# A change to a kernel

A Trainium2 kernel in raw Bass. Each change is traced through the code before it is run; then its result is given, and at the end why.

## The inputs

From the reference program:

~~~python
kernel_name = 'mk_gnn_preln_d2_gnn_r16_14cde9'
~~~

The reference program's inputs, by name, type and shape:

~~~text
x: float32 [3125, 256]
src: int32 [103125]
dst: int32 [103125]
edge_type_16: int32 [103125]
L0_gnn_W1: float32 [256, 256]
L0_gnn_b1: float32 [256]
L0_gnn_W2: float32 [256, 256]
L0_gnn_b2: float32 [256]
L0_gnn_W3: float32 [256, 256]
L0_gnn_b3: float32 [256]
L1_gnn_relvectors: float32 [16, 256]
L1_gnn_w_ih: float32 [768, 256]
L1_gnn_w_hh: float32 [768, 256]
L1_gnn_b_ih: float32 [768]
L1_gnn_b_hh: float32 [768]
~~~

## The kernel

This version passes the check below. Parts that the changes do not touch are left out, as marked.

~~~python
from contextlib import ExitStack
import concourse.bass as bass
from concourse import mybir
ALU = mybir.AluOpType
ACT = mybir.ActivationFunctionType
AX_X = mybir.AxisListType.X
F32, F16, I32 = mybir.dt.float32, mybir.dt.float16, mybir.dt.int32
RMAX = bass.bass_isa.ReduceOp.max
P = 128
EPS = 1e-5
BANK = 512
QUARTERS = 4
# ... lines 13 to 32 left out
BLOCK = 32
class Count:
    def __init__(self, sem, by=1):
        self.sem, self.by, self.n = sem, by, 0
# ... lines 37 to 42 left out
def program(nc, x, src, dst, rel, convs, relvec, w_ih_t, w_hh_t, b_ih, b_hh, x1_dram, table_dram, mixed_dram, second_dram, h_dram, out):
# ... lines 44 to 66 left out
    SP, PE, DVE, ACTE, POOL = nc.sync, nc.tensor, nc.vector, nc.scalar, nc.gpsimd
    def rows(t):
        return P if t < T - 1 else TAIL
    with ExitStack() as ctx:
        def sb(name, shape, dt):
            return ctx.enter_context(nc.sbuf_tensor(name, shape, dt))
        def sem(name):
            return ctx.enter_context(nc.semaphore(name))
        count = sb("count", [P, T, CW], F16)
# ... lines 76 to 158 left out
        def piece(of, n, dt=F16):
            size = n if dt == F16 else 2 * n
            words = of[:, at_piece[0]:at_piece[0] + size]
# ... lines 162 to 188 left out
        NEAR, FAR = 3, 4
# ... lines 190 to 265 left out
        def load_rows(engine, row, of, got):
            engine.dma_start(row[:, 0:Q - 1, :], of[0:whole * SUPER].rearrange("(q p e) -> p q e", p=P, e=SUPER)).then_inc(got, 16)
            engine.wait_ge(pads_set, PADS)
            for r0, r1 in ((0, rest // 16 * 16), (rest // 16 * 16, rest)):
                engine.dma_start(row[r0:r1, Q - 1, :], of[(whole + r0) * SUPER:(whole + r1) * SUPER].rearrange("(p e) -> p e", e=SUPER)).then_inc(got, 16)
            engine.dma_start(row[rest:rest + 1, Q - 1, 0:LEFT], of[FULL * SUPER:E].rearrange("(p e) -> p e", p=1)).then_inc(got, 16)
# ... lines 272 to 286 left out
        def prepare_pool():
            POOL.wait_ge(ident_zeroed, 1)
            POOL.affine_select(out=ident[:, :], in_=ident[:, :], compare_op=ALU.not_equal, fill=1.0,
                               base=0, pattern=[[-1, P]], channel_multiplier=1).then_inc(ident_made, 1)
            POOL.iota(iota_i[:, :], pattern=[[1, IOTA], [0, 2]], base=0, channel_multiplier=0).then_inc(iotas_made, 1)
            POOL.iota(steps_w, pattern=[[0, Q], [1, WINDOW]], base=0, channel_multiplier=0).then_inc(iotas_made, 1)
# ... lines 293 to 323 left out
        def prepare_dve():
# ... lines 325 to 356 left out
            DVE.tensor_tensor(chain[0:1, 0:NS - 1], start_f[0:1, 1:NS], start_f[0:1, 0:NS - 1], ALU.subtract).then_inc(*dve_seq.up())
# ... lines 358 to 401 left out
            DVE.tensor_tensor(origin_steps, origin[:, :, 1:QUARTERS], origin[:, :, 0:QUARTERS - 1], ALU.subtract).then_inc(*dve_seq.up())
            DVE.tensor_tensor(gap_after, next_row, origin[:, :, QUARTERS - 1], ALU.subtract).then_inc(*dve_seq.up())
# ... lines 404 to 406 left out
            DVE.tensor_tensor(key_r.rearrange("p q (j e) -> p (q j) e", e=P), by_quarter,
                              origins.unsqueeze(2).to_broadcast([P, Q * QUARTERS, P]), ALU.subtract).then_inc(keys_made, 1)
# ... lines 409 to 429 left out
            DVE.tensor_tensor(broken_rows[:, 0, :, :], row_max, origin, ALU.subtract).then_inc(*dve_seq.up())
            DVE.tensor_tensor(broken_rows[:, 1, :, :], origin, row_min, ALU.subtract).then_inc(*dve_seq.up())
            DVE.tensor_tensor(broken_rows[:, 2, :, :], row_max, next_row.unsqueeze(2).to_broadcast([P, Q, QUARTERS]),
                              ALU.subtract).then_inc(*dve_seq.up())
            DVE.wait_ge(*dve_seq.now)
            DVE.tensor_scalar(broken_gaps, gap_after, float(SPAN), None, ALU.is_gt).then_inc(*dve_seq.up())
            DVE.tensor_tensor(broken_rows, broken_rows, limits.unsqueeze(2).to_broadcast([P, 3, Q, QUARTERS]), ALU.subtract).then_inc(*dve_seq.up())
# ... lines 437 to 506 left out
        def x_sums_dve(first, end):
            DVE.wait_ge(x_stats, end)
            DVE.scalar_tensor_tensor(out=moments[:, first:end, 0], in0=x_raw[:, first:end, 1], scalar=-1.0, in1=x_raw[:, first:end, 4],
                                     op0=ALU.mult, op1=ALU.subtract).then_inc(x_summed, 1)
        def x_variance_dve():
            DVE.wait_ge(x_stats, T)
            half = D // 2
            DVE.tensor_tensor(newt[:, 0, :], x_raw[:, :, 1], x_raw[:, :, 4], ALU.subtract).then_inc(*dve_seq.up())
# ... lines 515 to 544 left out
        STATE_LOADS = P // BLOCK
        def loads_of(order, i):
            return h_in[i % 2], 16 * STATE_LOADS * sum(1 if rows(order[n]) == P else HALVES for n in range(i % 2, i + 1, 2))
        def state_load_sp(order, i):
            t = order[i]
            of = state_rows(t).rearrange("(b c f j n) -> j c f b n", c=BLOCK, f=HALVES, n=BLOCK, j=STATE_LOADS)
            for j in range(STATE_LOADS):
                to = h_t[i % 2][j * BLOCK:(j + 1) * BLOCK, :, :].rearrange("c f (b n) -> c f b n", n=BLOCK)[:, :, 0:blocks(t), :]
                for f in [slice(0, HALVES)] if rows(t) == P else [slice(f, f + 1) for f in range(HALVES)]:
                    SP.dma_start(to[:, f, :, :], of[j][:, f, :, :]).then_inc(h_in[i % 2], 16)
# ... lines 555 to 560 left out
        def gru_weights_sp():
            for of, rz, n in ((w_ih_t, w_ih_rz, w_ih_n), (w_hh_t, w_hh_rz, w_hh_n)):
                halves = of.rearrange("(f p) g -> p f g", p=P)
# ... lines 564 to 677 left out
            DVE.tensor_tensor(v, ni[0:m, :], v, ALU.add).then_inc(n_sum, 1)
            DVE.tensor_tensor(h, h, rz_gate[0:m, D:2 * D], ALU.mult).then_inc(z_used, 1)
            DVE.wait_ge(z_used, i + 1)
            DVE.tensor_tensor(h, h, x1_tile[slot][0:m, :], ALU.add).then_inc(*dve_seq.up())
            DVE.wait_ge(new_n, i + 1)
            DVE.wait_ge(shared, i + 1)
            DVE.tensor_tensor(v, v, new_share[k][0:m, :], ALU.mult).then_inc(*dve_seq.up())
            DVE.wait_ge(*dve_seq.now)
            DVE.tensor_tensor(h, h, v, ALU.add).then_inc(result, 1)
        for engine in (SP, PE, DVE, ACTE, POOL):
            engine.wait_ge(verdict_in, 1)
        verdict_reg = nc.values_load(verdict_i[0:1, 0:1], min_val=0, max_val=(3 * Q * QUARTERS + Q) * P + 3 + SETTLES)
        (win_done, win_written, counts_done, hist_due, degrees_done, factors_ready,
         table_high, table_ready, tile_looped, chunk_looped) = (sem(n) for n in (
             "win_done", "win_written", "counts_done", "hist_due", "degrees_done",
             "factors_ready", "table_high", "table_ready", "tile_looped", "chunk_looped"))
        w_nodes_in, bias1_in, small_in = [sem(f"w_nodes_in{i}") for i in range(2)], sem("bias1_in"), sem("small_in")
        rel_counted, rel_out, rel_placed = (sem(n) for n in ("rel_counted", "rel_out", "rel_placed"))
        rel_stored = [sem(f"rel_stored{k}") for k in range(REL_STAGES)]
        chapter_in = [sem(f"chapter_in{k}") for k in range(2)]
        x_turned, x_turned_out, x_weighted, tail_cleared = (sem(n) for n in ("x_turned", "x_turned_out", "x_weighted", "tail_cleared"))
        x_centred = [sem(f"x_centred{i}") for i in range(2)]
        ranks_counted, counts_out, columns_read = sem("ranks_counted"), sem("counts_out"), sem("columns_read")
        tail_zeroed, tail_doubled, low_moved, rel_rows_free = (sem(n) for n in ("tail_zeroed", "tail_doubled", "low_moved", "rel_rows_free"))
        early_stored = [sem(f"early_stored{k}") for k in range(2)]
        RELOADS = [(first, min(first + 6, EARLY)) for first in range(0, EARLY, 6)]
        nodes_in = [sem(f"nodes_in{g}") for g in range(len(RELOADS))]
        abs_made, abs_summed, small_maxed, small_reduced, scales_ready = (sem(n) for n in (
            "abs_made", "abs_summed", "small_maxed", "small_reduced", "scales_ready"))
        sums_done, sums_out, conv_done, conv_read, node_scaled, node_high, node_ready = (sem(n) for n in (
            "sums_done", "sums_out", "conv_done", "conv_read", "node_scaled", "node_high", "node_ready"))
        pair_mixed, pair_high, pair_ready, far_stored = (sem(n) for n in ("pair_mixed", "pair_high", "pair_ready", "far_stored"))
        far_in = [sem(f"far_in{c}") for c in range(FAR)]
# ... lines 711 to 717 stand in the diff
        x_again = [sem(f"x_again{k}") for k in range(XS)]
        x1_out = [sem(f"x1_out{k}") for k in range(XS)]
        chunks = [0, NC - 1, *range(1, NC - 1)]
        tiles_of = {c: list(range(c * CHUNK // P, min((c + 1) * CHUNK // P, T))) for c in range(NC)}
        order = [t for c in chunks for t in tiles_of[c]]
        place = {t: i for i, t in enumerate(order)}
        done_before = [sum(len(tiles_of[c]) for c in chunks[:i]) for i in range(NC + 1)]
        SCALE_STEPS = 6
        SUMS_AT = 6
        CENTRE_AT = 6
        TURN_AT = 8
        COUNTS_AT = 23
        COLUMNS_AT = 7
        COLUMNS_OUT_AT = 22
        LATER_TURNS = 8
        VARIANCE_AT = T + 1
        ROOT_AT = 16
        NODES_AT = WINDOW
        LOW_AT = NODES_AT + 1
        HIGH_AT = LOW_AT + 2 * Q
        HIST_AT = 32
        WEIGHT_AT = 36
        SCALE_AT = 37
        DEGREE_AT = 41
        WEIGH_AT = 36
        FACTORS_AT = 43
        AHEAD_ACT = 2
        LOW_PART_AT = WEIGH_AT + BATCH * BEATS + 2
        OUT_AT, OUT_ACT_AT, OUT_LOW_AT = 5, 3, 12
        def rows_for(beat):
            return (beat // BEATS + 1) // BATCH
        def pair_of(beat):
            return beat // (BATCH * BEATS)
# ... lines 751 to 787 left out
        def build_pe():
            PE.wait_ge(keys_out, 5)
            for s in range(NS):
# ... lines 791 to 793 left out
                if s in WORDS_AT:
                    offset_words.extend(load_offsets(1 + WORDS_AT.index(s)))
# ... lines 796 to 939 left out
        def beside_dve(beat):
# ... lines 941 to 995 left out
            if 0 <= t < T:
                m = rows(t)
                DVE.wait_ge(table_high, t + 1)
                DVE.scalar_tensor_tensor(out=node_a[0:m, t, 1, :], in0=weighed(t)[0:m, :], scalar=newt[0:m, 0, t:t + 1], in1=node_a[0:m, t, 0, :],
                                         op0=ALU.mult, op1=ALU.subtract).then_inc(table_ready, 1)
# ... lines 1001 to 1061 left out
        def out_low_dve(u):
            m, k = rows(u), u % 2
            DVE.wait_ge(node_high, u + 1)
            DVE.tensor_tensor(out_table(u)[0:m, 1, :], shaped[k][0:m, :], out_table(u)[0:m, 0, :], ALU.subtract).then_inc(node_ready, 1)
# ... lines 1066 to 1188 left out
        def sums_pe(h, nodes, c, f, tail_rows, sources, first, last, ready_at, between):
# ... lines 1190 to 1193 left out
            for n, t in enumerate(sources):
# ... lines 1195 to 1198 left out
                if k == DOUBLED and ready_at is not None:
                    PE.wait_ge(tail_doubled, 32)
                    PE.wait_ge(low_moved, 32)
                    PE.wait_ge(rel_rows_free, 1)
# ... lines 1203 to 1221 left out
            for f in range(HALVES):
                done = PE.matmul(ps[0:m, b, 0:D], sums[f][:, at_col:at_col + m], weight[i % 2][:, f, :], start=(f == 0),
                                 stop=(f == HALVES - 1))
            done.then_inc(conv_done, 1)
        def first_ready(t):
            return (nodes_in[t // 6], 16) if t < EARLY else (node_ready, t + 1)
        def nothing(n):
            pass
        def layers_pe():
            PE.wait_ge(win_written, NS)
            PE.wait_ge(chunk_looped, 1)
            for u in range(EARLY, T):
                m = rows(u)
                PE.wait_ge(conv_read, u - OUT_SLOTS + 1)
                for t in range(T):
                    last = PE.matmul(out_slot(u)[0:m, :], count[:, t, u * P:u * P + m], node_a[:, t, :, :].rearrange("p a d -> p (a d)"),
                                     start=(t == 0), stop=(t == T - 1))
                last.then_inc(conv_done, 1)
            def last_convs(n):
                if n == CONVS_AT:
                    half_convs_pe(PAIRS_OUT[-1], 1)
            for i, c in enumerate(PLAIN):
                for f in range(HALVES):
                    h, ready_at = HALVES * i + f, None if i or f else first_ready
                    sources = range(T - 1) if ready_at is None else [t for t in order if t != T - 1]
                    sums_pe(h, node_b, c, f, REL_ROW, with_tail(h, REL_ROW, sources), True, True, ready_at, nothing)
                    if f == 0 and i:
                        convs_pe(1, 0, i - 1)
            for p in PAIRS_OUT:
                second_sums_pe(p)
            for i, c in enumerate(chunks):
                if i == 0:
                    PE.wait_ge(*second_taken_at(PAIRS_OUT[-1], "c21"))
# ... lines 1255 to 1261 stand in the diff
                    if f == 0:
                        convs_pe(2, H_THIRD, i - 1)
            PE.wait_ge(rel_placed, NS)
            paired_sums_pe(0, paired_sums_first_pe)
            for p in range(1, 3):
                paired_sums_pe(p, paired_sums_next_pe)
            for n in range(gru_before(2), T):
                gru_pe(n)
        def convs_pe(layer, h0, i):
            c = chunks[i]
            PE.wait_ge(sums_out, h0 + HALVES * (i + 1))
            PE.wait_ge(w_in[layer], 16)
            for t in tiles_of[c]:
                conv_pe(layer * T + place[t], layer, t, t * P - c * CHUNK, [agg[:, f, :] for f in range(HALVES)])
        gru_order = [*range(0, 8), T - 1, *range(8, T - 1)]
        first_sum, rest_sum = far_stage.rearrange("p c a d -> p (c a d)").bitcast(F32), pair_b[:, 0:2, :]
        block_sums = [(agg[:, 0, :], agg[:, 1, :], *(weight[f].rearrange("p f d -> p (f d)") for f in range(2))),
                      tuple(block_sums_b)]
        BLOCK_22, BLOCK_11, BLOCK_12, BLOCK_21 = range(4)
        def gru_before(p):
            return 8 * p + 1 if p else 0
        def columns_of(p, half):
            return slice(p * FREED + half * CHUNK, p * FREED + (half + 1) * CHUNK)
        def block(p, half, odd):
            return count[:, odd:T - 1:2, columns_of(p, half)]
        T1, B11, B21, B22, T2, T3, T4 = range(NEAR + FAR)
        OF_BLOCK = {T1: (1, 0), B11: (0, 0), B21: (0, 1), B22: (0, 1), T2: (1, 0), T3: (1, 0), T4: (1, 1)}
        PRODUCTS = [(T1, B11, B21, T4, T2, B22, T3), (B11, T1, B21, T2, B22, T4, T3)]
        BLOCKS_OUT = ("t1", "c11", "t2", "c12", "t3", "c21", "c22")
        STEPS = ("s2", "s4", "s3")
# ... lines 1292 to 1299 stand in the diff
        PARTS, PART_PAIRS = 4, PAIRED // 4
        PART_TILES = 2 * PART_PAIRS
        PARTS_AT, HIGHS_AT = 10, (4, 16)
        def tiles_a(first):
            return node_a[:, first:first + PART_TILES, :, :].rearrange("p t a d -> p (t a d)")
        def slot(first):
            return tiles_a(first).rearrange("p (i a d) -> p i a d", a=2, d=P)
        def second_place(p, which):
            if p == 1:
                return slot(SLOT_P if which in (T1, T2) else SLOT_Q)
            if which in (T1, T2):
                return slot(SLOT_P)
            f = 1 if which == T4 else 0
            return node_b[:, 0:T - 1:2, :, f * P:(f + 1) * P]
        def second_table(p, which, i, part):
            if which in (B11, B21, B22):
                odd, f = int(which != B11), int(which == B22)
                return node_b[:, 2 * i + odd, part, f * P:(f + 1) * P]
            return second_place(p, which)[:, i, part, :]
        SECOND_IN = {(1, T1): (nodes_in[0], 32), (1, T2): (nodes_in[0], 48), (2, T1): (nodes_in[0], 64), (2, T2): (nodes_in[0], 80),
                     (1, T4): (nodes_in[1], 32), (1, T3): (nodes_in[1], 48), (2, T4): (nodes_in[2], 48), (2, T3): (nodes_in[3], 48)}
        PART_ORDER = (T1, T3, T4, T2)
        part_sums = tiles_a(PARTS_AT).bitcast(F32).rearrange("p (c n) -> p c n", c=4)
        part_f16 = [tiles_a(first).rearrange("p (c i a d) -> p c i a d", c=4, a=2, d=P) for first in HIGHS_AT]
        def second_product_at(p, which):
            return product_done, 7 * (p - 1) + SECOND_PRODUCTS.index(which) + 1
        def second_taken_at(p, which):
            return first_out, 3 * (p - 1) + TAKEN.index(which) + 1
        def second_added_at(p, which):
            return block_out, 6 * (p - 1) + ADDED.index(which) + 1
        def second_step_at(which, p):
            return step_made, SECOND_STEPS.index((which, p)) + 1
        SECOND_BANK = {T1: 0, T4: 0, B21: 1, B22: 1, B11: 2, T2: 2, T3: 2}
        TAIL_SUMS = 3
# ... lines 1334 to 1346 left out
        def second_sums_pe(p):
            PE.wait_ge(*SECOND_IN[p, T1])
            PE.wait_ge(*second_step_at("s1", p))
# ... lines 1350 to 1368 left out
            PE.wait_ge(*second_step_at("s2", p))
# ... lines 1370 to 1372 left out
            PE.wait_ge(*second_step_at("s4", p))
            second_product_pe(p, B22, True, (1, 0)).then_inc(product_done, 1)
            PE.wait_ge(*SECOND_IN[p, T3])
            PE.wait_ge(*second_step_at("s3", p))
            PE.wait_ge(*second_added_at(p, "c12"))
            second_product_pe(p, T3, False, None).then_inc(product_done, 1)
# ... lines 1379 to 1385 left out
        def parts_dve(b):
            tiles = slice(b * PART_TILES, (b + 1) * PART_TILES)
            if b:
                DVE.wait_ge(parts_low, b)
# ... lines 1390 to 1394 left out
            for odd in range(2):
                of = node_b[:, tiles.start + odd:tiles.stop:2, :, :].rearrange("p i a (f d) -> p i a f d", f=HALVES)
                to = part_sums[:, 2 * odd:2 * odd + 2, :].rearrange("p f (i d) -> p i f d", i=PART_PAIRS)
                DVE.tensor_tensor(to, of[:, :, 0, :, :], of[:, :, 1, :, :], ALU.add).then_inc(*dve_seq.up())
            b11, b12, b21, b22 = (part_sums[:, c, :] for c in range(4))
            DVE.wait_ge(*dve_seq.now)
            DVE.tensor_tensor(b11, b12, b11, ALU.subtract).then_inc(*dve_seq.up())
            DVE.tensor_tensor(b12, b12, b22, ALU.subtract).then_inc(*dve_seq.up())
            DVE.wait_ge(*dve_seq.now)
            DVE.tensor_tensor(b22, b22, b11, ALU.subtract).then_inc(*dve_seq.up())
            DVE.wait_ge(*dve_seq.now)
            DVE.tensor_tensor(b21, b21, b22, ALU.subtract).then_inc(pair_mixed, 1)
        def part_stored_at(b):
            return early_stored[b % 2], 16 * (len(range(b % 2, EARLY, 2)) + b // 2 + 1)
        def parts_rows(b, part):
            return part_f16[b % 2][:, :, :, part, :].rearrange("p c i d -> p (c i) d")
        def parts_low_dve(b):
            DVE.wait_ge(pair_high, b + 1)
            DVE.tensor_tensor(parts_rows(b, 1), part_sums.rearrange("p c (i d) -> p (c i) d", d=P), parts_rows(b, 0), ALU.subtract).then_inc(parts_low, 1)
        def parts_high_act(b):
            ACTE.wait_ge(pair_mixed, b + 1)
            if b >= 2:
                ACTE.wait_ge(*part_stored_at(b - 2))
            ACTE.activation(parts_rows(b, 0), part_sums.rearrange("p c (i d) -> p (c i) d", d=P), ACT.Copy).then_inc(pair_high, 1)
        def parts_store_act(b):
            ACTE.wait_ge(parts_low, b + 1)
            size = PART_PAIRS * 2 * P
            ACTE.dma_start(second_dram[:, :, b * size:(b + 1) * size].rearrange("c p n -> p c n"),
                           part_f16[b % 2].rearrange("p c i a d -> p c (i a d)")).then_inc(early_stored[b % 2], 16)
        def second_load_act(p, which):
            to = second_place(p, which)
            of = second_dram[PART_ORDER.index(which), :, :].rearrange("p (i a d) -> p i a d", a=2, d=P)
            if (p, which) in ((2, T4), (2, T3)):
                for part in range(2):
                    ACTE.dma_start(to[:, :, part, :], of[:, :, part, :]).then_inc(SECOND_IN[p, which][0], 16)
            else:
                ACTE.dma_start(to, of).then_inc(SECOND_IN[p, which][0], 16)
        def second_take_act(p, which):
            to, of = {"t1": (second_22, T1), "c11": (second_11, B21), "c21": (second_21, T4)}[which]
            ACTE.wait_ge(*second_product_at(p, of))
            if which == "c11":
                ACTE.wait_ge(conv_done, T + done_before[chunks.index(2 * p - 1 if p == 1 else 2 * p - 2) + 1])
            elif p == 1:
                ACTE.wait_ge(conv_read, T)
            else:
                ACTE.wait_ge(conv_done, T + done_before[chunks.index(2 * p - 1) + 1])
# ... lines 1441 to 1448 stand in the diff
                DVE.wait_ge(tile_looped, EARLY)
                DVE.wait_ge(*dve_seq.now)
            else:
                DVE.wait_ge(*second_product_at(p, {"s2": T1, "s4": B21, "s3": T2}.get(which, T3)))
# ... lines 1453 to 1458 stand in the diff
                                     "c21": (second_21, SECOND_BANK[T3], second_21, T3), "c22": (second_22, SECOND_BANK[T3], second_22, T3)}[which]
            DVE.wait_ge(*second_product_at(p, after))
            DVE.wait_ge(*second_taken_at(p, {"c11": "c11", "c21": "c21"}.get(which, "t1")))
            if which == "c12":
                DVE.wait_ge(conv_done, T + done_before[chunks.index(2 * p - 1 if p == 1 else 2 * p - 2) + 1])
            if which in ("tail", "b22", "c22"):
                DVE.wait_ge(*second_added_at(p, {"tail": "c12", "b22": "c12", "c22": "tail"}[which]))
            DVE.scalar_tensor_tensor(out=to, in0=ps[:, bank, :], scalar=scales[:, 3:4], in1=plus,
                                     op0=ALU.mult, op1=ALU.add).then_inc(block_out, 1)
        def product_at(p, which):
            if which == "last":
                return last_done, p + 1
            return product_done, 14 + 7 * p + PRODUCTS[p > 0].index(which) + 1
# ... lines 1472 to 1478 stand in the diff
            if which in (T2, T3):
                return 7
            return {B11: 3, B21: 0, T4: 3 if p else 2}[which]
        def table_of(which, i, part):
            return near[:, which, i, part, :] if which < NEAR else far[:, which - NEAR, i, part, :]
        def product_pe(p, which, pairs_of, start, after):
            half, odd = OF_BLOCK[which]
            for n, i in enumerate(pairs_of):
                for part in range(2):
                    done = PE.matmul(ps[:, bank_of(p, which), :], table_of(which, i, part), count[:, 2 * i + odd, columns_of(p, half)],
                                     start=(start and n == 0 and part == 0), stop=False, skip_group_check=True)
                after(n)
            return done
        def tail_pe(p, which, f, half):
            rows_of = slice(0, REL_ROW + R)
            for part in range(2):
                done = PE.matmul(ps[:, bank_of(p, which), :], node_b[rows_of, T - 1, part, f * P:(f + 1) * P],
                                 count[rows_of, T - 1, columns_of(p, half)], start=False, stop=(part == 1), skip_group_check=True)
            return done
        def rest_pe():
            cols = slice((T - 1) * P, N)
            for f, whole in enumerate(((B11, B21), (B11, T1, B22))):
                to = ps[:, 4, f * P:f * P + TAIL]
                for which in whole:
                    for i in range(PAIRED):
                        for part in range(2):
                            PE.matmul(to, table_of(which, i, part), count[:, 2 * i + (which in (B21, B22)), cols],
                                      start=(which == B11 and i == 0 and part == 0), stop=False, skip_group_check=True)
                for part in range(2):
                    done = PE.matmul(to, node_b[0:REL_ROW + R, T - 1, part, f * P:(f + 1) * P], count[0:REL_ROW + R, T - 1, cols],
                                     start=False, stop=(part == 1), skip_group_check=True)
            done.then_inc(rest_done, 1)
        def paired_sums_pe(p, sums_of):
# ... lines 1512 to 1514 left out
        def last_tail_pe(p):
            PE.wait_ge(*block_out_at(p, "t3"))
            tail_pe(p, T3, 1, 1).then_inc(last_done, 1)
        def paired_sums_first_pe(p):
# ... lines 1519 to 1543 left out
            PE.wait_ge(*step_at(p, "s2"))
            product_pe(p, T2, range(PAIRED), True, nothing).then_inc(product_done, 1)
            PE.wait_ge(*block_out_at(p, "t1"))
            PE.wait_ge(*step_at(p, "s4"))
            product_pe(p, B22, range(PAIRED), False, nothing)
            tail_pe(p, B22, 1, 0).then_inc(product_done, 1)
            PE.wait_ge(far_in[T3 - NEAR], 16)
            PE.wait_ge(*block_out_at(p, "t2"))
            PE.wait_ge(*step_at(p, "s3"))
            product_pe(p, T3, range(PAIRED), False, nothing).then_inc(product_done, 1)
        def paired_sums_next_pe(p):
# ... lines 1555 to 1568 left out
            PE.wait_ge(*step_at(p, "s2"))
# ... lines 1570 to 1572 left out
            PE.wait_ge(*step_at(p, "s4"))
# ... lines 1574 to 1583 left out
            PE.wait_ge(*step_at(p, "s3"))
            product_pe(p, T3, every, False, nothing).then_inc(product_done, 1)
# ... lines 1586 to 1601 left out
        def first_sums_dve(p):
            DVE.wait_ge(*dve_seq.now)
            x = block(p, 1, 0)
            DVE.tensor_tensor(x, x, block(p, 1, 1), ALU.add).then_inc(first_summed, 1)
        def step_dve(p, which):
            to, of, after = {"s2": (block(p, 1, 0), block(p, 0, 0), T1), "s4": (block(p, 0, 1), block(p, 1, 0), B21),
                             "s3": (block(p, 1, 0), block(p, 1, 1), T2)}[which]
            DVE.wait_ge(*product_at(p, after))
            DVE.wait_ge(first_summed, p + 1)
            if which != "s2":
                DVE.wait_ge(*step_at(p, STEPS[STEPS.index(which) - 1]))
            DVE.tensor_tensor(to, to, of, ALU.subtract).then_inc(step_made, 1)
        def block_dve(p, which):
            blocks_of = block_sums[p % 2]
            to, of, plus, after = {"t1": (BLOCK_22, T1, first_sum, T1), "c11": (BLOCK_11, B21, first_sum, B21),
                                   "t2": (BLOCK_12, T2, first_sum, T2), "c12": (BLOCK_12, B22, blocks_of[BLOCK_12], B22),
                                   "t3": (BLOCK_21, T3, first_sum, T3), "c21": (BLOCK_21, T4, blocks_of[BLOCK_21], T4),
                                   "c22": (BLOCK_22, T3, blocks_of[BLOCK_22], "last")}[which]
# ... lines 1620 to 1623 left out
            DVE.scalar_tensor_tensor(out=blocks_of[to], in0=ps[:, bank_of(p, of), :], scalar=scales[:, 5:6], in1=plus,
# ... lines 1625 to 1628 left out
        def relu_tiles_dve(layer, tiles, first, nodes_next):
            for n, t in enumerate([*tiles, None]):
# ... lines 1631 to 1640 left out
                if n:
                    DVE.wait_ge(node_high, j + 1)
                    DVE.tensor_tensor(nodes_next[0:mb, before, 1, :], scaled[kb][0:mb, :], nodes_next[0:mb, before, 0, :],
                                      ALU.subtract).then_inc(node_ready, 1)
                if t is not None:
                    DVE.wait_ge(conv_read, first + n + 1)
                    if first + n >= 2:
                        DVE.wait_ge(node_ready, first + n - 1)
                    DVE.tensor_scalar(scaled[k][0:m, :], work[k][0:m, :], 0.0, dscale[0:m, t:t + 1],
                                      ALU.max, ALU.mult).then_inc(node_scaled, 1)
        def layers_dve():
            for u in range(EARLY, T):
                out_bias_dve(u)
                if u == EARLY:
                    DVE.memset(node_b[:, T - 1, :, :], 0.0).then_inc(tail_zeroed, 1)
                if u > EARLY:
                    out_low_dve(u - 1)
            out_low_dve(T - 1)
            DVE.wait_ge(node_scaled, T)
            node_factor_dve(1)
            DVE.wait_ge(biases_in, 32)
            def relu_chunk(c):
                relu_tiles_dve(1, tiles_of[c], T + done_before[chunks.index(c)], node_a)
            for b in range(2):
                parts_dve(b)
                second_step_dve("s1", b + 1)
                parts_low_dve(b)
            parts_dve(2)
            parts_low_dve(2)
            relu_chunk(PLAIN[0])
            parts_dve(3)
            parts_low_dve(3)
            relu_chunk(PLAIN[1])
            for p in PAIRS_OUT:
# ... lines 1675 to 1686 stand in the diff
                second_add_dve(p, "b22")
                second_add_dve(p, "c21")
                second_add_dve(p, "c22")
                relu_chunk(2 * p)
            relu_chunk(2 * PAIRS_OUT[-1] + 1)
# ... lines 1692 to 1703 stand in the diff
                norm_dve(i, c)
            last = tiles_of[chunks[-1]]
            step_dve(0, "s2")
            block_dve(0, "t1")
            block_dve(0, "c11")
            step_dve(0, "s4")
            for t in last[:2]:
                state_dve(t)
            block_dve(0, "t2")
            step_dve(0, "s3")
            block_dve(0, "c12")
            for t in last[2:]:
                state_dve(t)
            for k in range(XS):
                DVE.wait_ge(x1_out[k], 16 * len(range(k, T, XS)))
            for which in ("t3", "c21", "c22"):
                block_dve(0, which)
            loops_dve(NC - 1, chunks[-1])
            for p in range(1, 3):
                n = gru_before(p - 1)
                step_dve(p, "s2")
                block_dve(p, "t1")
                block_dve(p, "c11")
                step_dve(p, "s4")
                gru_tile_dve(gru_order, n)
                block_dve(p, "t2")
                step_dve(p, "s3")
                gru_tile_dve(gru_order, n + 1)
                block_dve(p, "c12")
                for g in range(n + 2, n + 6):
                    gru_tile_dve(gru_order, g)
                block_dve(p, "t3")
                block_dve(p, "c21")
                for g in range(n + 6, gru_before(p) - 1):
                    gru_tile_dve(gru_order, g)
                block_dve(p, "c22")
                gru_tile_dve(gru_order, gru_before(p) - 1)
            for n in range(gru_before(2), T):
                gru_tile_dve(gru_order, n)
        def loops_dve(i, c):
            DVE.wait_ge(sums_done, H_THIRD + HALVES * (i + 1))
            loops(ALU.subtract, tiles_of[c][0], tiles_of[c][-1] + 1).then_inc(chunk_looped, 1)
            if c % 2:
                DVE.wait_ge(chunk_looped, 2 + i)
                first_sums_dve(c // 2)
        def state_dve(t):
            n, m = place[t], blocks(t) * BLOCK
            if n >= 2:
                DVE.wait_ge(*stores_of(order, n - 2))
            for f in range(HALVES):
                done = DVE.transpose(h_blocks[n % 2][0:m, f * P:(f + 1) * P], shaped_tile(t)[0:m, f, :])
            done.then_inc(state_turned, 1)
        def shaped_tile(t):
            if t == T - 1:
                return pair_a[:, 4:6, :]
            return pairs[t // 2 % 2][:, 2:4, :] if t % 2 else pairs[t // 2 % 2][:, 1:8:6, :]
        def pair_mix_dve(i):
            pair = pairs[i % 2]
            DVE.wait_ge(x1_shaped, place[2 * i + 1] + 1)
            DVE.tensor_tensor(pair[:, 0:6:5, :], pair[:, 7, :].unsqueeze(1).to_broadcast([P, 2, P]), pair[:, 1:4:2, :], ALU.subtract).then_inc(*dve_seq.up())
            DVE.wait_ge(*dve_seq.now)
            DVE.tensor_tensor(pair[:, 4, :], pair[:, 3, :], pair[:, 0, :], ALU.subtract).then_inc(*dve_seq.up())
            DVE.wait_ge(*dve_seq.now)
            DVE.tensor_tensor(pair[:, 6, :], pair[:, 2, :], pair[:, 4, :], ALU.subtract).then_inc(pair_mixed, 1)
        def pair_low_dve(i):
            pair, to = pairs[i % 2], far_of(i)
            DVE.wait_ge(pair_high, PARTS + 2 * i + 1)
            DVE.tensor_tensor(near[:, :, i, 1, :], pair[:, 0:NEAR, :], near[:, :, i, 0, :], ALU.subtract).then_inc(pair_ready, 1)
            DVE.wait_ge(pair_high, PARTS + 2 * i + 2)
            DVE.tensor_tensor(to[:, :, 1, :], pair[:, NEAR:NEAR + FAR, :], to[:, :, 0, :], ALU.subtract).then_inc(pair_ready, 1)
        def far_of(i):
            return far_stage if i < EARLY_PAIRS else far[:, :, i, :, :]
        def norm_dve(nth, c):
            tiles = tiles_of[c]
            cols = slice(tiles[0], tiles[-1] + 1)
            for t in tiles:
                n = place[t]
# ... lines 1781 to 1803 left out
            if c == NC - 1:
                m = rows(T - 1)
                DVE.wait_ge(node_high, 2 * T + 1)
                DVE.tensor_tensor(node_b[0:m, T - 1, 1, :], scaled[0][0:m, :], node_b[0:m, T - 1, 0, :], ALU.subtract).then_inc(node_ready, 1)
                state_dve(T - 1)
                return
            of = [t // 2 for t in tiles[::2]]
            for i in of:
                pair_mix_dve(i)
            for i in of:
# ... lines 1814 to 1824 left out
        def layers_act():
# ... lines 1826 to 1854 left out
            for p in PAIRS_OUT:
# ... lines 1856 to 1859 left out
                if p == 2:
                    ACTE.wait_ge(*second_product_at(p, B11))
                    second_load_act(p, T3)
                second_take_act(p, "c21")
                if p == 1:
                    second_load_act(p, T3)
                    ACTE.wait_ge(*second_product_at(p, T2))
                    second_load_act(p + 1, T1)
                highs(2 * p)
            highs(2 * PAIRS_OUT[-1] + 1)
# ... lines 1870 to 1904 left out
        def norm_act(c, between):
# ... lines 1906 to 1908 left out
            ACTE.wait_ge(norm_ready, chunks.index(c) + 1)
# ... lines 1910 to 1918 left out
            of = [t // 2 for t in tiles[::2]]
            for i in of:
# ... lines 1921 to 1927 left out
            for i in of:
# ... lines 1929 to 1936 left out
                if between and i == of[0]:
                    between()
        def layers_sp():
            SP.wait_ge(conv_done, T)
            SP.wait_ge(*second_product_at(PAIRS_OUT[-1], T3))
# ... lines 1942 to 1957 left out
            for c in chunks:
                if c == chunks[-1]:
                    SP.wait_ge(sums_done, H_THIRD + HALVES * NC)
                    SP.wait_ge(far_stored, 16 * EARLY_PAIRS)
                    for which in (T4, T2, B22, T3):
# ... lines 1963 to 1978 left out
            SP.wait_ge(*step_at(0, "s3"))
# ... lines 1980 to 1989 left out
                state_load_sp(gru_order, i)
            SP.wait_ge(*product_at(0, T3))
            gru_biases_sp()
            gru_load_sp(gru_order, 2)
            for i in (T - 2, T - 1):
                SP.wait_ge(*stores_of(order, i))
            for n in range(T):
                gru_tile_sp(gru_order, n, True)
            gru_end_sp()
        def fast_pool():
            for t in range(1, T, 2):
                m = rows(t)
                POOL.wait_ge(x_summed, min(t // 6, XG) + 1)
                POOL.tensor_scalar(h1[0:m, t, :], h1[0:m, t, :], 2.0, moments[0:m, t, 0:1], ALU.mult, ALU.add).then_inc(x_centred[1], 1)
            POOL.wait_ge(small_maxed, 2)
            POOL.partition_all_reduce(fours[:, 2:5], bounds[:, 4:7], P, RMAX).then_inc(small_reduced, 1)
            POOL.wait_ge(ident16_made, 1)
            for u in range(EARLY):
                POOL.wait_ge(win_written, settled(u))
                loops(ALU.add, u, u + 1, POOL).then_inc(tile_looped, 1)
            POOL.wait_ge(win_written, NS)
            for s in range(NS):
                chapter, at_place = divmod(s, CHAPTER * GROUP)
                if at_place == 0:
                    POOL.wait_ge(chapter_in[chapter % 2], 16 * ((GROUP + 1) * (chapter // 2 + 1) + (chapter == CHAPTERS - 1)))
                if at_place % LOADS == 0:
                    n = min(LOADS, NS - s)
                    start_of = nc.values_load_multi_w_load_instructions(
                        chapter_starts[:, chapter % 2, at_place:at_place + n], engines=[mybir.EngineType.Pool], min_val=0, max_val=N - 1,
                        skip_runtime_bounds_check_because="the verdict above: every start is a destination, 0 to N - 1")[1]
                if s:
                    POOL.wait_ge(rel_placed, s)
                to = count[rel_rows, T - 1, bass.ds(start_of[at_place % LOADS], WINDOW)]
# ... lines 2023 to 2028 stand in the diff
            build_pe()
            layers_pe()
            build_dve()
            layers_dve()
            build_act()
            layers_act()
            build_sp()
            layers_sp()
            fast_pool()
        for c, n in zip(counts_of_both, counted):
            c.n = n
        at[0] = PIECES * CW
        node_iota = early(N)
        hot = early(N)
        sums = early(HALVES * N).rearrange("p (f n) -> p f n", f=HALVES)
        message, relation_row = early(D), early(D)
        source_id, target_id, relation_id = (early(1, I32) for _ in range(3))
        ones_g, zeros_g = early(P), early(BANK)
        node_iota_i = hot.bitcast(I32)
        a32, b32 = (n.bitcast(F32).rearrange("p (t d) -> p t d", t=T) for n in (flat_a, flat_b))
        idle_here = iter((win_done, win_written, counts_done, hist_due, degrees_done, factors_ready, table_high, table_ready, tile_looped,
                          chunk_looped, rel_counted, rel_out, rel_placed, x_turned, x_turned_out, x_weighted, tail_cleared, ranks_counted))
        def idle_sem(name):
            return next(idle_here)
        pe_seq = Count(idle_sem("pe_seq"))
        source_here, target_here, relation_here, hot_here, block_done, numbered = (
            idle_sem(n) for n in ("source_here", "target_here", "relation_here", "hot_here", "block_done", "numbered"))
        message_here = [Count(idle_sem(f"message_here{i}"), 16) for i in range(4)]
        row_here = Count(idle_sem("row_here"), 16)
        table_out, w_again_in = Count(idle_sem("table_out"), 16), idle_sem("w_again_in")
        x_again_in = [Count(idle_sem(f"x_again_in{k}"), 16) for k in range(2)]
        x1_stored = [Count(idle_sem(f"x1_stored{k}"), 16) for k in range(2)]
        EDGE_BLOCKS, EDGES_LEFT = E // P, E % P
# ... lines 2062 to 2078 left out
        def block_pool(k, layer, table, relations):
            if table is not None:
                POOL.wait_ge(source_here, 16)
                POOL.sem_inc(source_here, -16)
                POOL.indirect_dma_start(out=message[0:k, :], out_offset=None, in_=table,
                                        in_offset=bass.IndirectOffsetOnAxis(ap=source_id[0:k, 0:1], axis=0)).then_inc(message_here[layer].sem, 16)
            if relations:
                POOL.wait_ge(relation_here, 16)
                POOL.sem_inc(relation_here, -16)
                POOL.indirect_dma_start(out=relation_row[0:k, :], out_offset=None, in_=relvec,
# ... lines 2089 to 2108 left out
        def each_edge_block(f, layer=None, table=None, relations=False):
            def block(k, nth, ids):
                block_sp(k, ids, table, relations)
                block_dve(k)
                block_pool(k, layer, table, relations)
                block_pe(k, nth, f, layer, table, relations)
            with nc.Fori(0, EDGE_BLOCKS) as i:
                block(P, i, lambda v: v[0:EDGE_BLOCKS * P].rearrange("(b p) -> b p", p=P)[bass.ds(i, 1), :].rearrange("b p -> p b"))
            if EDGES_LEFT:
                block(EDGES_LEFT, EDGE_BLOCKS, lambda v: v[EDGE_BLOCKS * P:E].rearrange("(p b) -> p b", b=1))
# ... lines 2119 to 2123 left out
        def sum_all(layer, nodes, with_loops, relations):
# ... lines 2125 to 2128 left out
            POOL.wait_ge(*table_out.now)
# ... lines 2130 to 2189 left out
        def norm_relu_act(t, to, of):
            m = rows(t)
            settle(ACTE)
            ACTE.activation(to[0:m, t, :], of, ACT.Relu, bias=negmr[0:m, t:t + 1], scale=rstd[0:m, t:t + 1]).then_inc(*act_seq.up())
        with nc.Else():
# ... lines 2195 to 2207 left out
            for engine in (POOL, DVE, PE):
# ... lines 2209 to 2212 left out
            POOL.iota(node_iota_i, pattern=[[1, N]], base=0, channel_multiplier=0).then_inc(numbered, 1)
# ... lines 2214 to 2291 left out
~~~

## The check

Each version is built for the chip and then run in the instruction-level simulator with its race detector on. The run must end, and the outputs must be finite and agree with the reference within bounds. A version can fail by a data race, a semaphore race, a deadlock, NaN or inf, wrong values, a read of memory that it has not written, or a refusal by the build. The simulator fills memory that was never written with NaN and refuses most reads of bytes that still belong to an earlier tile.

## Change 1, to the kernel above

~~~diff
--- before.py
+++ after.py
@@ -711,7 +711,7 @@
         first_summed, product_done, last_done, rest_done, rest_out, first_out, block_out, step_made = (sem(n) for n in (
             "first_summed", "product_done", "last_done", "rest_done", "rest_out", "first_out", "block_out", "step_made"))
         rel_cleared, rel_again, rel_high, rel_table = (sem(n) for n in ("rel_cleared", "rel_again", "rel_high", "rel_table"))
-        parts_low = sem("parts_low")
+        parts_low, restored = sem("parts_low"), sem("restored")
         x1_added, norm_ready, x1_shaped = sem("x1_added"), sem("norm_ready"), sem("x1_shaped")
         x_tile = [xt[0][:, :], xt[1][:, :], weight[1][:, 0, :], weight[1][:, 1, :]]
         XS = len(x_tile)
@@ -1255,7 +1255,7 @@
                     first_sums_pe(H_THIRD, node_a, DOUBLED, lambda t: (node_ready, T + place[t] + 1), last_convs)
                     continue
                 if c // 2 in PAIRS_OUT:
-                    PE.wait_ge(*second_step_at("a21" if c % 2 else "a12", c // 2))
+                    PE.wait_ge(*restored_at("a21" if c % 2 else "a12", c // 2))
                 for f in range(HALVES):
                     h = H_THIRD + HALVES * i + f
                     sums_pe(h, node_a, c, f, DOUBLED, with_tail(h, DOUBLED, range(T - 1)), True, True, None, nothing)
@@ -1292,8 +1292,8 @@
         PLAIN, PAIRS_OUT = chunks[:3], (1, 2)
         SECOND_PRODUCTS = (T1, B21, B11, T4, T2, B22, T3)
         TAKEN, ADDED = ("t1", "c11", "c21"), ("c11", "c12", "tail", "b22", "c21", "c22")
-        SECOND_STEPS = [("s1", 1), ("s1", 2), ("s2", 1), ("s4", 1), ("s3", 1), ("s2", 2), ("s4", 2), ("y", 1), ("a12", 1), ("a21", 1),
-                        ("s3", 2), ("y", 2), ("a12", 2), ("a21", 2)]
+        SECOND_STEPS = [("s1", 1), ("s1", 2), ("s2", 1), ("s4", 1), ("s3", 1), ("s2", 2), ("s4", 2), ("s3", 2)]
+        RESTORED = ("y", "a12", "a21")
         second_11, second_12 = agg[:, 0, :], agg[:, 1, :]
         second_21, second_22 = xt_both[:, :, :].rearrange("p a d -> p (a d)"), weight[0].rearrange("p f d -> p (f d)")
         SLOT_P, SLOT_Q = 18, 12
@@ -1441,8 +1441,7 @@
             ACTE.activation(to, ps[:, SECOND_BANK[of], :], ACT.Copy, scale=scales[:, 3:4]).then_inc(first_out, 1)
         def second_step_dve(which, p):
             a11, y, x, a22 = block(p, 0, 0), block(p, 0, 1), block(p, 1, 0), block(p, 1, 1)
-            to, of, op = {"s1": (x, a22, ALU.add), "s2": (x, a11, ALU.subtract), "s4": (y, x, ALU.subtract), "s3": (x, a22, ALU.subtract),
-                          "y": (y, x, ALU.add), "a12": (y, a22, ALU.add), "a21": (x, a11, ALU.add)}[which]
+            to, of, op = {"s1": (x, a22, ALU.add), "s2": (x, a11, ALU.subtract), "s4": (y, x, ALU.subtract), "s3": (x, a22, ALU.subtract)}[which]
             n = SECOND_STEPS.index((which, p))
             if which == "s1":
                 DVE.wait_ge(conv_done, T)
@@ -1453,6 +1452,19 @@
             if n:
                 DVE.wait_ge(step_made, n)
             DVE.tensor_tensor(to, to, of, op).then_inc(step_made, 1)
+        def restored_at(which, p):
+            return restored, 3 * (p - 1) + RESTORED.index(which) + 1
+        def restore_pool(p):
+            a11, y, x, a22 = block(p, 0, 0), block(p, 0, 1), block(p, 1, 0), block(p, 1, 1)
+            POOL.wait_ge(rel_rows_free, 1)
+            if p > 1:
+                POOL.wait_ge(*restored_at("a21", p - 1))
+            POOL.wait_ge(*second_product_at(p, T3))
+            POOL.tensor_tensor(y, y, x, ALU.add).then_inc(restored, 1)
+            POOL.wait_ge(*restored_at("y", p))
+            POOL.tensor_tensor(y, y, a22, ALU.add).then_inc(restored, 1)
+            POOL.wait_ge(*restored_at("a12", p))
+            POOL.tensor_tensor(x, x, a11, ALU.add).then_inc(restored, 1)
         def second_add_dve(p, which):
             to, bank, plus, after = {"c11": (second_11, SECOND_BANK[B11], second_11, B11), "c12": (second_12, SECOND_BANK[T2], second_22, T2),
                                      "tail": (second_22, TAIL_SUMS, second_22, T4), "b22": (second_12, SECOND_BANK[B22], second_12, B22),
@@ -1472,7 +1484,7 @@
         def block_out_at(p, which):
             return block_out, 12 + 7 * p + BLOCKS_OUT.index(which) + 1
         def step_at(p, which):
-            return step_made, 14 + 3 * p + STEPS.index(which) + 1
+            return step_made, 8 + 3 * p + STEPS.index(which) + 1
         def bank_of(p, which):
             if which in (T1, B22):
                 return 1
@@ -1675,12 +1687,7 @@
                 second_step_dve("s2", p)
                 relu_chunk(PLAIN[2] if p == 1 else 2 * p - 1)
                 second_step_dve("s4", p)
-                if p == 2:
-                    second_step_dve("y", 1)
                 second_add_dve(p, "c11")
-                if p == 2:
-                    second_step_dve("a12", 1)
-                    second_step_dve("a21", 1)
                 second_add_dve(p, "c12")
                 second_step_dve("s3", p)
                 second_add_dve(p, "tail")
@@ -1692,12 +1699,9 @@
             relation = slice(REL_ROW, REL_ROW + R)
             DVE.wait_ge(conv_done, 2 * T)
             DVE.memset(node_b[:, T - 1, :, :], 0.0).then_inc(rel_cleared, 1)
-            second_step_dve("y", 2)
             DVE.wait_ge(rel_high, 1)
             DVE.scalar_tensor_tensor(out=node_b[relation, T - 1, 1, :], in0=xt[0][relation, :], scalar=scales[relation, 2:3],
                                      in1=node_b[relation, T - 1, 0, :], op0=ALU.mult, op1=ALU.subtract).then_inc(rel_table, 1)
-            second_step_dve("a12", 2)
-            second_step_dve("a21", 2)
             for i, c in enumerate(chunks):
                 if i + 1 < NC:
                     loops_dve(i, c)
@@ -2023,6 +2027,8 @@
                 POOL.tensor_tensor(to, to, chapter_counts[chapter % 2][:, at_place // GROUP, at_place % GROUP, :], ALU.add).then_inc(rel_placed, 1)
             POOL.wait_ge(rel_placed, NS)
             POOL.memset(node_a[rel_rows, T - 1, 0, :], 0.0).then_inc(rel_rows_free, 1)
+            for p in PAIRS_OUT:
+                restore_pool(p)
         counts_of_both = (dve_seq, act_seq, root_due, root_done)
         counted = [c.n for c in counts_of_both]
         with nc.If(verdict_reg == 0):
~~~

### Trace

1. Hunks in order.
- 711: adds semaphore `restored`.
- 1255: in the third layer PE waits `restored_at("a21" if c % 2 else "a12", c // 2)` instead of a `step_made` value.
- 1292: `SECOND_STEPS` shrinks from 14 entries to 8; `RESTORED` names y, a12, a21.
- 1441: DVE step table loses the three restore steps.
- 1453: adds `restored_at` and `restore_pool`, with Pool writing `count` blocks y and x.
- 1472: `step_at` base goes from 14 to 8.
- 1675 and 1692: six DVE calls are removed.
- 2023: Pool runs `restore_pool(1)` and `restore_pool(2)` after the `rel_rows_free` memset.

2. Arithmetic. After s1, s2, s4, s3: x = a21+a22-a11-a22 = a21-a11, and y = a12-(a21+a22-a11). Pool's y+x gives a12-a22, then +a22 gives a12, and x+a11 gives a21. This matches the removed DVE formulas in the same order. Each Pool instruction waits for the preceding `restored` value, so the cores are also ordered through completion. The values are right if nothing interferes.

3. Operand legality. `POOL.tensor_tensor` acts on SBUF fp16 `count`, with no PSUM operand. The pool queue already adds into `count` in place for `rel_placed`. The shared port with DVE blocks one engine for a time, which the Trainium skill's SBUF page describes as a lock, not a fault. This closes.

4. Step counts. DVE issue order is s1(1), s1(2), s2(1), s4(1), s3(1), s2(2), s4(2), s3(2), giving indices 0 to 7. Each call waits `step_made >= n` with its own index, and the order in the `PAIRS_OUT` loop agrees. After s3(2) the value is 8. `step_at(0,"s2")` = 8+0+0+1 = 9, the first paired step; `step_at(2,"s3")` = 8+6+2+1 = 17. The waits in `second_sums_pe` use names; the printed ones are s1, s2, s4, s3, which survive. The left-out ones are not visible.

5. Does Pool start too early on y and x? `POOL.wait_ge(*second_product_at(p, T3))` is 7 for p=1 and 14 for p=2. PE issues B22 (the reader of y) before T3 (the reader of x), and matmuls complete in order. PE waited `second_step_at("s3", p)` before T3, so DVE's s3 and s4 writes are behind the same chain. The entry side is ordered.

6. Deadlock? `restore_pool(1)` needs `rel_rows_free`, which Pool itself raises, and T3(1), which needs nothing from `restored`. PE first waits on `restored` at the fourth third-layer chunk. The printed chain has no cycle. Pool values run 1, 2, 3 for p=1 and 4, 5, 6 for p=2, all increments from one engine in waited order, so the waits are not ambiguous.

7. Removed waits. DVE's y(1) used to wait for T3(1) before `second_add_dve(2, "c11")`. That add still waits for product B11's neighbour B21 of p=2 and taken c11, whose ACT side waits on `conv_done`. The y(2) wait on T3(2) is repeated by c22(2), which has `after` = T3. These close.

8. Exit side, reading of restored blocks. The chunks are [0, NC-1, 1, 2, 3, 4, 5], since `PLAIN` is three chunks and two pairs follow. For c=2 PE waits `restored >= 2`, which covers y of pair 1, meaning the odd tiles of chunk 2's columns. The even tiles of these columns, a11, were never altered. For c=3 it waits 3; for c=4, 5; for c=5, 6. PE reads correct data.

9. Exit side, later writers of the same blocks. What does DVE do after PE's chunk? `loops_dve(i, c)` waits `sums_done >= H_THIRD + HALVES*(i+1)` and then runs `loops(ALU.subtract, tiles_of[c][0], ...)`, which takes the self loops off `count` at the diagonal of the chunk's tiles. The body of `loops` is left out, but its arguments are the tiles and its operations add and subtract the self loops.
- First trip c=0, then the last chunk, then c=1: pair 0 or tail columns, not touched by Pool's restore.
- c=2, i=3: with 512-column chunks, the tiles are 8 to 11 and the columns 1024 to 1535. Diagonals of tiles 9 and 11 lie in y, of tiles 8 and 10 in a11 = `block(1, 0, 0)` = `count[:, 0:T-1:2, ...]`.
- Pool's third instruction for pair 1 is `POOL.tensor_tensor(x, x, a11, ALU.add)`, which reads all of that a11, diagonals included.

10. Is DVE's write at c=2 ordered after that Pool read? DVE waits only for `sums_done` of c=2. PE's chunk 2 waited `restored_at("a12", 1)`, value 2. The a21 instruction raises it to 3, and the first wait for 3 or more is PE's at c=3, issued after the sums of c=2. Another path is needed to close this. `restored` is awaited only by PE and Pool. `rel_rows_free` and `rel_placed` are raised before `restore_pool`. `chunk_looped` comes from DVE. No printed edge runs from Pool's a21(1) completion to DVE's c=2 subtraction. Formerly all three restore steps ran on DVE's own queue ahead of `loops_dve`, with a21 before PE could pass its c=3 wait. That order, with DVE's own waits behind those steps, went with the move.

11. Pair 2 repeats it. At c=4 PE waits 5 and DVE then subtracts on the diagonals of tiles 16 to 19. Tiles 16 and 18 lie in `block(2, 0, 0)`, which Pool's a21(2) reads before raising 6. The a22 side differs: it is written by c=3 or c=5 loops, after PE waited for a21, so a12's read is safe. `first_sums_dve(1)` writes x after `sums_done` of c=3, also behind a21(1).

12. Consequence of the race if lost: Pool would add a diagonal one too small into x, giving wrong counts. By durations it is likely won. Pool's three passes over about 6144 elements each last tens of microseconds, and the p=2 products and three earlier chunks stand between for pair 1. So values would probably come out right, while the accesses stay unordered.

13. Weighing. Steps 2 to 8 close. Step 10 is an unordered read by Pool and write by DVE of the same `count` bytes, present on every schedule as a missing edge, even where timing hides it. It comes before any value fault. What remains uncertain is the hidden body of `loops` and whether the detector credits a wait with only its required increments. The forecast is a data race report on `count` between Pool's a21 restore and DVE's self-loop subtraction.

Verdict before the run: it fails with a data race (chance of passing: 24 in 100).

### Result

The version failed with a data race.

~~~text
RaceCondition: Single-core race (core 0)
WRITE(count) without proper synchronization with prior op READ(count) which is Pool instruction #250, but this WRITE is only synchronized with Pool instructions through #249.
Prior Instruction I-20607 :  PL TensorTensor wait:S[restored]>=2 out=[dt.float16@count_set+1536:[[78600, 128], [6288, 12], [1, 512]]] in=[dt.float16@count_set+1536:[[78600, 128], [6288, 12], [1, 512]], dt.float16@count_set+1024:[[78600, 128], [6288, 12], [1, 512]]] op=AluOpType.add  update:S[restored]++1
Current Instruction I-13862 : DVE TensorTensor wait:S[sums_done]>=14 out=[dt.float16@count_set+26176:[[78600, 128], [3272, 4], [1, 128]]] in=[dt.float16@count_set+26176:[[78600, 128], [3272, 4], [1, 128]], dt.float16@ident16_set:[[128, 128], [0, 4], [1, 128]]] op=AluOpType.subtract  update:S[chunk_looped]++1
~~~

## Trying a fix

Steps 9 and 10 found this. Pool #250, waiting `restored>=2`, is a21 of pair 1 reading a11 at `count_set+1024`. DVE's subtraction at +26176 is tile 8's diagonal, and its `sums_done>=14` (i=3) reaches only #249, a12. A repair must make `loops_dve` wait for a21, for pair 2 too.

~~~diff
--- before.py
+++ after.py
@@ -1747,4 +1747,6 @@
         def loops_dve(i, c):
             DVE.wait_ge(sums_done, H_THIRD + HALVES * (i + 1))
+            if c // 2 in PAIRS_OUT:
+                DVE.wait_ge(*restored_at("a21", c // 2))
             loops(ALU.subtract, tiles_of[c][0], tiles_of[c][-1] + 1).then_inc(chunk_looped, 1)
             if c % 2:
~~~

DVE now waits for `restored` 3 before the loops of chunks 2 and 3, and for 6 before those of chunks 4 and 5, so both a21 reads finish first. Pool's restores wait for T3 and for Pool itself, never for these loops, so no cycle arises. Pool's next increment follows the counted ones, so the waits are unambiguous. The remaining risk is another order, in left-out lines, that the removed DVE steps once supplied. Chance of passing: 87 in 100.

The patched version passed the check.

The run confirms the missing order and its cure; the patched version was not run on a chip. The wait is needed at c=2 and 4; at c=3 and 5 it repeats what PE already waited for before those sums. DVE's even-chunk loops can no longer overlap a21, while PE's sums still can. Raising PE's even-chunk wait to `restored_at("a21", c // 2)` is another place to mend this (not run). Pair 2's wait was not tested alone.

## Why change 1 failed

The deciding rule is from the Trainium skill's architecture page: engines run independently, and only a semaphore orders their accesses. A chip therefore lacks the order too. A late Pool read would see a diagonal reduced by one.

Before the change the a21 step ran on DVE, ahead of `loops_dve`, and DVE's own waits on `step_made` or on its later instructions came between the two. Pool's increment comes at completion, after its reads, so a wait that counts it is a real order.

The trace in hindsight. The forecast was right. Step 10 decided it: `restored` value 2 reaches DVE through PE, value 3 does not.

Step 7 is false in "still waits for product B11's neighbour B21 of p=2": `second_add_dve(2, "c11")` has `after` B11, count 7+2+1 = 10. Step 10 is false in "the first wait for 3 or more is PE's at c=3": `restore_pool(2)` already has Pool wait for 3, though this gives DVE no order.

Steps 9 and 13 rested on the hidden `loops` body; the message settles it as a subtraction of the identity on four tiles. The detector doubt is settled too: it did not credit the wait with the later increment. Step 12's durations were a guess. Step 11's pair 2 race was not reported; the patched version's wait for 6 removes it.

To carry over. When in-place steps move from one engine's queue to another, list every later writer of each operand they read, not only the readers of their results, and check that the order reaching that writer covers the last moved step that reads the operand.
